# A change to a kernel

A Trainium2 kernel in raw Bass. Each change is traced through the code before it is run; then its result is given, and at the end why.

## The inputs

From the reference program:

~~~python
kernel_name = 'mk_conv_attn_hybrid_d4_conv_nchw128_r4_25f6aa'
~~~

The reference program's inputs, by name, type and shape:

~~~text
x: float32 [16, 32, 16, 16]
L0_conv_w_theta: float32 [4, 32]
L0_conv_w_phi: float32 [4, 32]
L0_conv_w_g: float32 [16, 32]
L0_conv_w_o: float32 [32, 16]
L0_conv_gamma: float32 [1]
L1_conv_gamma: float32 [32]
L1_conv_beta: float32 [32]
L1_conv_W_in: float32 [128, 32]
L1_conv_conv_w: float32 [64, 1, 4]
L1_conv_conv_b: float32 [64]
L1_conv_W_x: float32 [34, 64]
L1_conv_W_dt: float32 [64, 2]
L1_conv_b_dt: float32 [64]
L1_conv_A_log: float32 [64, 16]
L1_conv_D_skip: float32 [64]
L1_conv_W_out: float32 [32, 64]
L1_conv_W_p: float32 [32, 32]
L1_conv_b_p: float32 [32]
L1_conv_s1: float32 [1]
L1_conv_s2: float32 [1]
L2_attn_Wq: float32 [256, 32]
L2_attn_Wk: float32 [256, 32]
L2_attn_Wv: float32 [256, 32]
L2_attn_Wu: float32 [32, 256]
L2_attn_bu: float32 [32]
L2_ffn_router_w: float32 [32, 8]
L2_ffn_router_b: float32 [8]
L2_ffn_expert_w: float32 [8, 32, 32]
L2_ffn_expert_b: float32 [8, 32]
L3_attn_edge_index: int32 [2, 1048576]
L3_attn_edge_values: float32 [1048576]
L3_attn_positions: float32 [65536, 3]
L3_attn_qkv_w: float32 [32, 96]
L3_attn_qkv_b: float32 [96]
L3_attn_proj_w: float32 [32, 32]
L3_attn_proj_b: float32 [32]
L3_attn_gate_w: float32 [4, 1]
L3_attn_gate_b: float32 [4]
L3_ffn_ffn_w1: float32 [33, 19, 32, 128]
L3_ffn_ffn_b1: float32 [33, 19, 128]
L3_ffn_ffn_w2: float32 [33, 19, 128, 32]
L3_ffn_ffn_b2: float32 [33, 19, 32]
L3_ffn_wq: float32 [33, 19, 32, 32]
L3_ffn_wk: float32 [33, 19, 32, 32]
L3_ffn_wv: float32 [33, 19, 32, 32]
L3_ffn_wo: float32 [33, 19, 32, 32]
L3_ffn_attn_mask: bool [33, 19]
L3_ffn_ffn_mask: bool [33, 19]
~~~

## The kernel

This version passes the check below. Parts that the changes do not touch are left out, as marked.

~~~python
from contextlib import ExitStack
from itertools import islice
import concourse.bass as bass
from concourse import mybir
ALU = mybir.AluOpType
ACT = mybir.ActivationFunctionType
F32 = mybir.dt.float32
BF16 = mybir.dt.bfloat16
I32 = mybir.dt.int32
U32 = mybir.dt.uint32
U8 = mybir.dt.uint8
AX_X = mybir.AxisListType.X
AX_XY = mybir.AxisListType.XY
P = 128
C = 32
G = P // C
J = 4
N = 256
NT = J * N
HALF = 512
# ... lines 21 to 23 left out
def hybrid_kernel(nc, a, out):
    with ExitStack() as ctx:
        def sb(name, shape, dt=F32):
            return ctx.enter_context(nc.sbuf_tensor(name, shape, dt))
        def sem(name):
            return ctx.enter_context(nc.semaphore(name))
        ps = ctx.enter_context(nc.psum_tensor("ps", [P, 8, HALF], F32))
        def bank(k, n=1):
            return ps[:, k:k + n, :].rearrange("p a b -> p (a b)")
# ... lines 33 to 39 left out
        one_col = sb("one_col", [P, 1])
# ... lines 41 to 66 left out
        S = 16
        PARTS = 3
        BC = PARTS * 2 * S
        w_rows = sb("w_rows", [P, 2, 2, S])
        pick_state = sb("pick_state", [BC, S, 2, 64], BF16)
        skip_diag = sb("skip_diag", [P, P])
        late = sb("late", [P, 32 * P])
        parts = late[0:BC, 0:J * HALF].bitcast(BF16)
# ... lines 75 to 78 left out
        def area(at, n):
            return work[:, at * NT:(at + n) * NT]
# ... lines 81 to 92 left out
        TAPS = 4
# ... lines 94 to 97 left out
        u_act = area(5, 4)
        z_act = area(9, 4)
        dt_act = area(13, 4)
        dtu = area(17, 4)
        c_part = [area(1 + k, 1).bitcast(BF16)[:, 0:NT] for k in range(PARTS)]
        minus = sb("minus", [P, P], BF16)
        x1 = sb("x1", [P, J, N + TAPS - 1])
        x2 = sb("x2", [P, J, N + TAPS - 1])
# ... lines 106 to 119 stand in the diff
        rs4 = sb("rs4", [P, J])
        H2 = 8
        WT = N // C
        wq2 = sb("wq2", [C, H2, C])
        wk2 = sb("wk2", [C, H2, C])
        wv2 = sb("wv2", [C, H2, C])
# ... lines 126 to 131 left out
        older, upto, after = band[:, 0, :], band[:, 1, :], band[:, 2, :]
        idle_bf = sb("idle_bf", [P, HALF], BF16)
        zero_bf = sb("zero_bf", [P, P], BF16)
# ... lines 135 to 171 left out
        PLANES = 4
        flat2 = lambda t: t[:, :, :].rearrange("p a b -> p (a b)")
        e_row = [area(9 + 4 * k, 2).bitcast(I32) for k in range(3)] + [flat2(dA).bitcast(I32)]
        e_col = [area(11 + 4 * k, 2).bitcast(I32) for k in range(3)] + [flat2(dBu).bitcast(I32)]
        e_key = [t.bitcast(F32) for t in e_row]
        cand_i = hC[:, 0, 0:SEG].bitcast(U32)
        cand = hC[:, 1, 0:SEG]
        k_a = hC[:, 1, SEG:2 * SEG].bitcast(I32)
        k_b = hC[:, 1, 2 * SEG:3 * SEG].bitcast(I32)
        k_key = hC[:, 1, 3 * SEG:4 * SEG].bitcast(I32)
        seg_bits = b_sb[:, 1, 0:SEG].bitcast(I32)
        top48 = b_sb[:, 1, SEG:SEG + SLOTS]
        d_a = b_sb[:, 1, 320:320 + SLOTS].bitcast(I32)
        d_b = b_sb[:, 1, 384:384 + SLOTS].bitcast(I32)
        d_c = b_sb[:, 1, 448:448 + SLOTS].bitcast(I32)
        d_row = b_sb[:, 1, 512:512 + SLOTS].bitcast(I32)
        d_col = b_sb[:, 1, 576:576 + SLOTS].bitcast(I32)
        d_ok = b_sb[:, 1, 640:640 + SLOTS]
        d_new = b_sb[:, 1, 704:704 + SLOTS]
        d_at = b_sb[:, 1, 960:960 + SLOTS]
        weighed = b_sb[:, 1, 768:768 + PLANES * SLOTS].rearrange("p (s k) -> p s k", k=PLANES)
# ... lines 193 to 195 left out
        g_base = sb("g_base", [P, 2, G])
        halves = lambda t: t.bitcast(BF16).rearrange("p a b -> p (a b)")
        row_hot = [halves(t[:, :, :]).rearrange("p (s r) -> p s r", r=N) for t in (dA, dBu)]
        col_hot = hC[:, 0, 0:SLOTS * C // 2].bitcast(BF16).rearrange("p (s c) -> p s c", c=C)
        plane_hot = [hst[:, k, :].bitcast(BF16).rearrange("p (s k c) -> p s k c", k=PLANES, c=C)
                     for k in range(2)]
        planes = area(22, 1).rearrange("p (g r) -> p g r", g=G)
        turned = area(0, 1).rearrange("p (g r) -> p g r", g=G)
        table_at = area(1, 1)
        g_row = dBu[:, 0, 0:GW].bitcast(I32)
        g_col = dBu[:, 1, 0:GW].bitcast(I32)
        g_x = hC[:, 0, SLOTS * C // 2:SLOTS * C // 2 + GW].bitcast(I32)
        g_u = hC[:, 0, SLOTS * C // 2 + GW:SLOTS * C // 2 + 2 * GW]
        over = sb("over", [P, 2])
        over_i = sb("over_i", [1, 1], I32)
        tab = sb("tab", [P, 2 * C])
        tab_new = sb("tab_new", [P, 2 * C])
# ... lines 213 to 236 left out
        v3 = [flat2(dA), flat2(dBu)]
        vm3 = [flat2(hst), flat2(hC)]
# ... lines 239 to 254 left out
        p4 = area(8, 1)[:, 0:HALF]
        pt4 = area(9, 1)[:, 0:HALF]
        y4 = area(10, 1)
        w4 = area(11, 1)[:, 0:4 * C].rearrange("p (k c) -> p k c", c=C)
        w1_4 = area(11, 1)[:, HALF:HALF + F]
        w2_4 = area(11, 1)[:, HALF + F:HALF + F + C]
        b1_4 = area(11, 1)[:, HALF + F + C:HALF + F + C + 1]
        b2_4 = area(11, 1)[:, HALF + F + C + 8:HALF + F + C + 9]
# ... lines 263 to 304 left out
        rows_sb = sem("rows_sb")
        hot_used = sem("hot_used")
        planes_ps = sem("planes_ps")
        planes_sb = sem("planes_sb")
        planes_t = sem("planes_t")
        turned_sb = sem("turned_sb")
        gen_sb = sem("gen_sb")
        gen_t = sem("gen_t")
        over_sb = sem("over_sb")
        tab_dve = sem("tab_dve")
        gathered = sem("gathered")
# ... lines 316 to 380 left out
        FIRST_PS = dict(theta=1, phi=2, g=3, logits=4, values=6, turned=7, out=9)
        first_sb = sem("first_sb")
        FIRST_SB = dict(theta=1, phi=2, g=3, values=4, exp=5, turned=7)
# ... lines 384 to 406 left out
        dt_parts = sem("dt_parts")
        dt_log = sem("dt_log")
        dt_sb = sem("dt_sb")
        dt_later = sem("dt_later")
        dtu_sb = sem("dtu_sb")
        w_rows_sb = sem("w_rows_sb")
        b_rows_ps = sem("b_rows_ps")
        b_rows_sb = sem("b_rows_sb")
        b_out = sem("b_out")
        b_in = [sem(f"b_in{k}") for k in range(4)]
        part_ps = sem("part_ps")
# ... lines 418 to 425 stand in the diff
        dbu_done = sem("dbu_done")
        scan_done = sem("scan_done")
        hc_done = sem("hc_done")
        gated = sem("gated")
        wp_ps = sem("wp_ps")
# ... lines 431 to 445 left out
        def load_w1():
            over = lambda n, v: bass.AP(v.tensor, v.offset, [[0, n]] + [list(x) for x in v.ap])
            split = lambda n, t: t
            col = lambda v: v.rearrange("(c o) -> c o", o=1)
            for dst, name in ((ln_g, "gamma"), (ln_b, "beta"), (b_p[:, :], "b_p")):
                yield split(G, dst), over(G, col(a["L1_conv_" + name]))
# ... lines 452 to 460 left out
            for dst, name in ((conv_b, "conv_b"), (b_dt, "b_dt"), (d_skip, "D_skip")):
                yield split(2, dst[:, :]), over(2, col(a["L1_conv_" + name]))
            yield split(2, a_log[:, :]), over(2, a["L1_conv_A_log"])
# ... lines 464 to 531 left out
        def hold(eng, s_, value):
            eng.wait_ge(s_, value)
# ... lines 534 to 536 left out
            def link(ins):
                count[0] += 1
                ins.then_inc(chain, 1)
                eng.wait_ge(chain, count[0])
            return link
        def weigh_planes(eng, k, q):
            r = slice(CHUNK * q, CHUNK * (q + 1))
            return eng.tensor_tensor(plane_hot[k],
                                     col_hot[:, r, :].unsqueeze(2).to_broadcast([P, CHUNK, PLANES, C]),
                                     weighed[:, r, :].unsqueeze(3).to_broadcast([P, CHUNK, PLANES, C]),
                                     ALU.mult)
# ... lines 548 to 553 stand in the diff
                         a["x"].rearrange("(j g) c h w -> (g c) j (h w)", g=G)).then_inc(dma_x, 16)
            def load_edges(c):
                for k, dst in ((0, e_row), (1, e_col)):
                    src = a["L3_attn_edge_index"][k, :].rearrange("(p f) -> p f", p=P)
                    sp.dma_start(dst[c], src[:, c * EC:(c + 1) * EC]).then_inc(dma_e[c], 16)
            sp.wait_ge(filled, FILLED["nat"])
# ... lines 560 to 575 left out
            sp.wait_ge(b_rows_sb, 1)
            sp.dma_start(b_dram.rearrange("j m t -> (j m) t"), b_rows).then_inc(b_out, 16)
            for r in range(PARTS):
                sp.wait_ge(part_round, r + 1)
                for j in range(J):
                    sp.dma_start(parts[2 * S * r:2 * S * (r + 1), j * NT:(j + 1) * NT],
                                 c_part[r][2 * S * j:2 * S * (j + 1), :]).then_inc(c_in, 16)
            sp.wait_ge(b_out, 16)
# ... lines 584 to 591 stand in the diff
                    sp.wait_ge(dbu_done, i - 3)
                for v in range(2):
                    sp.dma_start(b_buf[i % 4][64 * v:64 * v + 64, :],
                                 broadcast_rows(b_dram[j, S * v + n, :], 64)).then_inc(b_in[i % 4], 16)
                if i == 4:
                    sp.wait_ge(filled, FILLED["w3"])
# ... lines 598 to 642 left out
        def _(pool):
# ... lines 644 to 646 left out
            nc.gpsimd.memset(zero_bf[:, :], 0.0)
# ... lines 648 to 669 left out
            for k, width in ((0, EF), (1, GW)):
                for g in range(G):
                    nc.gpsimd.memset(g_base[:, k, g:g + 1], float(C * width * g + 1 - ones))
# ... lines 673 to 680 left out
            link(nc.gpsimd.memset(one_col[:, :], 1.0))
# ... lines 682 to 705 left out
            for k in range(2):
                for v in range(2):
                    nc.gpsimd.tensor_scalar(w_rows[:, k, v, :], wx_t[:, 2 + k * S:2 + (k + 1) * S],
# ... lines 709 to 713 left out
            nc.gpsimd.tensor_copy(pick_state[:, :, :, :],
                                  diag[0:BC, :].rearrange("p (v n) -> p n v", v=2).unsqueeze(3)
                                  .to_broadcast([BC, S, 2, 64])).then_inc(w_rows_sb, 1)
# ... lines 717 to 752 left out
            def gather(i, done=gathered):
                nc.gpsimd.indirect_dma_start(
                    out=hit[:, i // C, 0, i % C:i % C + 1], out_offset=None,
                    in_=a["L3_attn_edge_values"].rearrange("(e o) -> e o", o=1),
                    in_offset=bass.IndirectOffsetOnAxis(ap=tab_i[:, i:i + 1], axis=0)).then_inc(done, 16)
            def state_input(i):
                j, n = i // S, i % S
                if i == 0:
                    pool.wait_ge(dtu_sb, 1)
                    pool.wait_ge(hot_used, 2)
                pool.wait_ge(b_in[i % 4], 32 * (i // 4 + 1))
                if i >= 2:
# ... lines 765 to 807 stand in the diff
                        nc.gpsimd.dma_start(dst, src[bass.ds(t, 1), :, :].rearrange(
                            "o p f -> (o p) f")).then_inc(gen_in, 16)
                    pool.wait_ge(gen_done, t + 1)
                    pool.sem_inc(loop_passed, 1)
                pool.wait_ge(tab_dve, 2)
                for i in range(2 * C):
                    gather(i, gathered_again)
# ... lines 815 to 829 left out
                nc.gpsimd.tensor_tensor(dst[:, :, 0:WT - 1, 1, :], src[:, :, 1:, :],
                                        after.unsqueeze(1).unsqueeze(1).to_broadcast([P, G, WT - 1, C]),
                                        ALU.mult).then_inc(p2_sb, 1)
            for u in range(UNITS):
                window_weights(u)
# ... lines 835 to 842 stand in the diff
            pool.wait_ge(hit_sb, 1)
            for k in range(2):
                nc.gpsimd.dma_start(bias_dram[k, :].rearrange("(s p c) -> p s c", s=2, c=C),
                                    hit[:, :, k, :]).then_inc(bias_out, 16)
            pool.wait_ge(bias_out, 32)
# ... lines 848 to 857 left out
        def _(act):
            def edge_floats(c):
                act.wait_ge(dma_e[c], 32)
                last = nc.scalar.activation(e_key[c], e_row[c], ACT.Copy, scale=-65536.0)
                if c > 0:
                    last = nc.scalar.activation(e_col[c].bitcast(F32), e_col[c], ACT.Copy)
# ... lines 864 to 869 left out
            nc.scalar.activation(theta, bank(0, 2), ACT.Copy).then_inc(first_sb, 1)
            act.wait_ge(filled, FILLED["bd"])
            for k, dst, groups in ((0, phi_bd, 2), (1, gp_bd, G)):
                act.wait_ge(pooled, POOLED["g" if k else "phi"])
                for g in range(groups):
                    r = slice(C * g, C * g + C)
                    last = nc.scalar.activation(dst[r, :, g, :], small[r, k, :, :], ACT.Copy)
# ... lines 877 to 879 left out
            nc.scalar.activation(vb, bank(0, 2), ACT.Copy).then_inc(first_sb, 1)
# ... lines 881 to 883 left out
            for h in range(2):
                act.wait_ge(first_ps, FIRST_PS["turned"] + h)
                nc.scalar.activation(pixels(att_t, h), bank(2 * h, 2), ACT.Copy).then_inc(first_sb, 1)
            edge_floats(2)
            n_act = [0]
            def link(ins):
                n_act[0] += 1
                ins.then_inc(act_chain, 1)
                act.wait_ge(act_chain, n_act[0])
# ... lines 893 to 916 left out
            def gate_input(q):
                part, jp = q // 2, q % 2
                dst = (u_act, z_act)[part][:, 2 * jp * NT:2 * (jp + 1) * NT].rearrange("p (j g t) -> p g j t", j=2, g=G)
# ... lines 920 to 932 left out
            def delta_parts(j):
# ... lines 934 to 938 left out
                nc.scalar.activation(dt_act[:, r], pre, ACT.Abs, bias=b_dt[:, :])
                nc.scalar.activation(dtu[:, r], pre, ACT.Relu, bias=b_dt[:, :]).then_inc(dt_parts, 1)
            def delta_log(j):
                r = slice(j * NT, (j + 1) * NT)
                act.wait_ge(dt_parts, j + 1)
                link(nc.scalar.activation(dt_act[:, r], dt_act[:, r], ACT.Exp, scale=-1.0))
                nc.scalar.activation(dt_act[:, r], dt_act[:, r], ACT.Ln, bias=1.0).then_inc(dt_log, 1)
            def round_part(r):
                act.wait_ge(part_ps, r + 1)
                nc.scalar.activation(c_part[r], bank(6, 2), ACT.Copy).then_inc(part_round, 1)
# ... lines 949 to 952 left out
            nc.scalar.activation(b_rows, bank(4, 2), ACT.Copy).then_inc(b_rows_sb, 1)
            round_part(0)
            delta_parts(2)
            round_part(1)
            delta_parts(3)
# ... lines 958 to 993 stand in the diff
            for g in range(G):
                r = slice(C * g, C * g + C)
                nc.scalar.activation(w_km[r, :, r], bank(6)[r, 0:H2 * C].rearrange("p (h c) -> p h c", c=C),
                                     ACT.Copy, scale=float(C) ** -0.5)
            nc.scalar.activation(w_vu[:, :], bank(7)[:, 0:H2 * C], ACT.Copy).then_inc(w2_sb, 1)
            norm_steps(3, eps5)
            def query_heads(h):
                act.wait_ge(qm_ps, h + 1)
                nc.scalar.activation(qm[:, :, h, :], bank(QM_BANK[h], 2).rearrange("p (t q) -> p t q", q=C),
                                     ACT.Copy).then_inc(qm_sb, 1)
            def window_keys(u):
# ... lines 1005 to 1007 left out
                nc.scalar.activation(s2_buf[u % 3].rearrange("p (s k) -> p s k", k=C),
                                     bank(0, 4).rearrange("p (s w k) -> p s w k", w=2, k=C)[:, :, 1, :],
                                     ACT.Copy).then_inc(s2_copied, 1)
# ... lines 1011 to 1026 left out
            nc.scalar.activation(gate_t, bank(0, 2)[0:G * E2, :], ACT.Copy).then_inc(gate_copied, 1)
            norm_steps(5, eps5)
            act.wait_ge(dma_w3, n_w3)
            link(nc.scalar.activation(b_qh[:, :], head_scale[:, :], ACT.Copy, scale=b_q3[:, :]))
# ... lines 1031 to 1041 left out
            for jp in range(2):
# ... lines 1043 to 1045 left out
                for j in (2 * jp, 2 * jp + 1):
                    act.wait_ge(o3_ps, j + 1)
                    nc.scalar.activation(o3[:, j * N:(j + 1) * N], bank(4 * (j % 2))[:, 0:N],
                                         ACT.Copy).then_inc(o3_sb, 1)
# ... lines 1050 to 1054 left out
            with act.Fori(0, ROUNDS) as outer:
                with act.If_ne(active, 0):
                    with act.Fori(0, ROUNDS) as inner:
                        i = outer * ROUNDS + inner
                        with act.If_ne(active, 0):
                            code, attends, feeds = step_flags(act, active)
                            with act.If(attends > 0):
                                hold(act, attn_pe, ATTN_PE * i + 1)
                                nc.scalar.activation(q4, bank(0, 2), ACT.Copy).then_inc(attn_act, 1)
                                hold(act, attn_pe, ATTN_PE * i + 2)
                                nc.scalar.activation(v4.rearrange("p (g t) -> p g t", g=G), ps[:, 4:8, 0:N],
                                                     ACT.Copy).then_inc(attn_act, 1)
# ... lines 1067 to 1075 left out
                                nc.scalar.activation(y4, bank(2, 2), ACT.Copy).then_inc(attn_act, 1)
# ... lines 1077 to 1093 left out
        def _(dve):
# ... lines 1095 to 1098 left out
            def edges(first, end):
                for piece in range(first, end):
# ... lines 1101 to 1224 left out
            def hot_rows(k, q):
                for s_ in range(CHUNK):
                    at = CHUNK * q + s_
                    last = V.tensor_scalar(row_hot[k][:, s_, :], rows_at[:, :], d_at[:, at:at + 1], None,
                                           ALU.is_equal)
                return last
            def table_indices(link):
                link(V.tensor_scalar(tab_i[:, :], tab[:, :], -1.0, 0.0, ALU.add, ALU.max))
                return V.tensor_scalar(hit[:, :, 1, :], tab[:, :].rearrange("p (s c) -> p s c", c=C), 0.0, None,
                                       ALU.is_gt)
            def planes_to_table(dst, base, link, source, room):
                weights = source[:, :, 0:2 * C]
                shares = source[:, :, 2 * C:2 * C * PLANES].rearrange("p g (k c) -> p g k c", c=2 * C)
                inv_i = room[:, 0:G * 2 * C].rearrange("p (g c) -> p g c", g=G).bitcast(I32)
                symbols = room[:, G * 2 * C:G * 2 * C * PLANES].rearrange("p (g k c) -> p g k c", g=G, c=2 * C)
                k3_ = PLANES - 1
                link(V.tensor_scalar(inv_i, weights.bitcast(I32), 23, None, ALU.logical_shift_right))
                link(V.tensor_scalar(inv_i, inv_i, -1, 254, ALU.mult, ALU.add))
                link(V.tensor_scalar(inv_i, inv_i, 23, None, ALU.logical_shift_left))
                link(V.tensor_tensor(symbols, shares, inv_i.bitcast(F32).unsqueeze(2)
                                     .to_broadcast([P, G, k3_, 2 * C]), ALU.mult))
                link(V.tensor_scalar(symbols, symbols, -0.25, float(1 << 23), ALU.add, ALU.add))
                link(V.tensor_scalar(symbols, symbols, -float(1 << 23), None, ALU.add))
                number = symbols[:, :, k3_ - 1, :]
                for k in range(k3_ - 2, -1, -1):
                    link(V.scalar_tensor_tensor(number, number, float(1 << SYMBOL), symbols[:, :, k, :],
                                                ALU.mult, ALU.add))
                link(V.tensor_tensor(number, number, base.unsqueeze(2).to_broadcast([P, G, 2 * C]), ALU.add))
                link(V.scalar_tensor_tensor(number, weights, 0.0, number, ALU.is_gt, ALU.mult))
                return V.tensor_reduce(dst, number.rearrange("p g c -> p c g"), AX_X, ALU.max)
            sort_slots(k_key.bitcast(F32), SLOTS // 8, link)
            link(V.tensor_reduce(over[:, 0:1], cand.rearrange("p (s e) -> p s e", e=8)[:, :, 7:8]
                                 .rearrange("p s e -> p (s e)"), AX_X, ALU.max))
            link(V.tensor_scalar(over[:, 0:1], over[:, 0:1], FAR, None, ALU.add))
            link(V.tensor_reduce(over[:, 1:2], k_key.bitcast(F32), AX_X, ALU.max))
            link(V.tensor_tensor(over[:, 0:1], over[:, 0:1], over[:, 1:2], ALU.max))
            link(V.tensor_scalar(over[:, 0:1], over[:, 0:1], 0.0, None, ALU.is_gt))
            link(V.tensor_scalar(weight[:, :], weight[:, :], 23, None, ALU.logical_shift_left))
            slot_fields(SLOTS, p_base[:, 0:1], link).then_inc(cols_sb, 1)
            dve.wait_ge(cols_sb, 1)
            for q in range(SLOTS // CHUNK):
                if q >= 2:
# ... lines 1267 to 1290 stand in the diff
                r = slice(j * NT, (j + 1) * NT)
                dve.wait_ge(y_ps, S * (j + 1))
                V.tensor_tensor(z_act[:, r], z_act[:, r], bank(6, 2), ALU.mult).then_inc(gated, 1)
            state_scan(0)
            for i in range(J * S):
                j, n = i // S, i % S
# ... lines 1297 to 1314 stand in the diff
            for h in range(2):
                link(norm_half(2, h, xn))
                V.tensor_scalar(xn[:, half(h)], xn[:, half(h)], ln_g, ln_b, ALU.mult,
                                ALU.add).then_inc(normed, 1)
            for h in range(2):
                dve.wait_ge(wp_ps, h + 1)
                V.scalar_tensor_tensor(X[:, half(h)], bank(4 + h), b_p[:, :], X[:, half(h)], ALU.add,
                                       ALU.add).then_inc(x_new, 1)
# ... lines 1323 to 1331 stand in the diff
                        inside[0] += 1
                        ins.then_inc(gen_chain, 1)
                        dve.wait_ge(gen_chain, GEN * t + inside[0])
                        dve.sem_inc(loop_passed, 1)
                    dve.wait_ge(gen_in, 32 * t + 32)
                    glink(V.tensor_tensor(g_x, g_row, g_col, ALU.bitwise_xor))
                    glink(V.scalar_tensor_tensor(g_u, g_x, 8.0, g_row, ALU.mult, ALU.max))
                    glink(V.scalar_tensor_tensor(k_b[:, 0:GW], g_row, float(C), g_x, ALU.mult, ALU.add))
                    glink(V.tensor_scalar(k_b[:, 0:GW], k_b[:, 0:GW], CELLS - 1, 13, ALU.bitwise_and,
                                          ALU.logical_shift_left))
                    glink(V.tensor_copy(k_a[:, 0:GW], rows_at[:, 0:GW]))
                    glink(V.tensor_tensor(k_b[:, 0:GW], k_b[:, 0:GW], k_a[:, 0:GW], ALU.bitwise_or))
                    glink(V.tensor_scalar(k_a[:, 0:GW], g_u, float(N), -1.0, ALU.is_lt, ALU.mult))
                    glink(V.tensor_scalar(k_b[:, 0:GW], k_b[:, 0:GW], 1 << 30, None, ALU.bitwise_or))
                    glink(V.tensor_tensor(k_key[:, 0:GW], k_b[:, 0:GW], k_a[:, 0:GW], ALU.bitwise_and))
                    sort_slots(k_key[:, 0:GW].bitcast(F32), GW // 8, glink)
                    glink(slot_fields(GW, p_base[:, 1:2], glink))
# ... lines 1349 to 1357 stand in the diff
                    assert inside[0] == GEN, inside[0]
                table_indices(flink).then_inc(tab_dve, 1)
            def norm(k):
                for h in range(2):
                    norm_half(k, h, xn).then_inc(normed, 1)
# ... lines 1363 to 1413 left out
            def bias_and_gates():
                dve.wait_ge(bias_in, 16 * 2 * H3)
                dg = diag[:, :].unsqueeze(1).to_broadcast([P, BL, C])
                link(V.memset(wgt[:, :, C:KN], 1.0))
                link(V.memset(msk[:, :, C:KN], 1.0))
                link(V.tensor_tensor(gate3[:, :, :], wgt[:, :, 0:C], dg, ALU.mult))
                link(V.tensor_tensor(wgt[:, :, 0:C], wgt[:, :, 0:C], gate3[:, :, :], ALU.subtract))
                link(V.tensor_tensor(wgt[:, :, 0:C], wgt[:, :, 0:C], dg, ALU.add))
                link(V.tensor_tensor(msk[:, :, 0:C], msk[:, :, 0:C], dg, ALU.max))
                dve.wait_ge(dma_w3, n_w3)
                link(V.tensor_scalar(gate3[:, :, :], wgt[:, :, 0:C], gate_w3[:, :], gate_b3[:, :], ALU.mult,
                                     ALU.add))
                link(V.tensor_tensor(gate3[:, :, :], gate3[:, :, :], msk[:, :, 0:C], ALU.mult))
                link(V.tensor_tensor(node_gate[:, 0:1], gate_w3[:, :], gate_b3[:, :], ALU.add))
                link(V.tensor_scalar(node_gate[:, 0:1], node_gate[:, 0:1], 1.0 / C, None, ALU.mult))
                link(V.tensor_scalar(gate3[:, :, :], gate3[:, :, :], node_gate[:, 0:1], None, ALU.add))
                link(V.tensor_scalar(flat3(msk), flat3(msk), -1.0, 1e30, ALU.add, ALU.mult))
                spread_g = lambda t: t[:, :, :].unsqueeze(2).to_broadcast([P, BL, G, KN])
                link(V.tensor_tensor(added, spread_g(msk), spread_g(wgt), ALU.add))
# ... lines 1433 to 1449 left out
            pick(sel_b, lg[:, :, :], top1)
            link(V.tensor_tensor(sel_a[:, :, :], sel_a[:, :, :], sel_b[:, :, :], ALU.add))
            link(V.tensor_tensor(gate[:, :, :], gate[:, :, :], sel_a[:, :, :], ALU.mult))
            link(V.tensor_reduce(top1[:, :], gate[:, :, :], AX_X, ALU.add))
            link(V.reciprocal(top1[:, :], top1[:, :]))
# ... lines 1455 to 1460 stand in the diff
                w = gate[:, G * t:G * t + G, :].unsqueeze(3)
                V.tensor_tensor(mix[t % 2].rearrange("p (e g c) -> p g e c", e=E2, g=G),
                                bank(4 + 2 * (t % 2), 2).rearrange("p (g e c) -> p g e c", g=G, c=C),
                                w.to_broadcast([P, G, E2, C]), ALU.mult).then_inc(ex_sb, 1)
# ... lines 1465 to 1471 stand in the diff
            keys_ps = bank(6, 2).rearrange("p (s k) -> p s k", k=C)
            link(V.tensor_reduce(mx3[:, 0, :], keys_ps, AX_X, ALU.add))
            for g in range(G):
                r = slice(C * g, C * g + C)
                V.tensor_scalar(k3[r, :, g, 0:C], keys_ps[r, :, :], b_k3[r, :], None, ALU.add)
# ... lines 1477 to 1482 left out
            def block_scores(j):
# ... lines 1484 to 1487 left out
                V.tensor_tensor(two(s3[k]), ps[:, 4 * k:4 * k + 4, 0:2 * G * KN],
# ... lines 1489 to 1618 left out
        def _(pe):
            T = nc.tensor
            def keep_warm(count, k):
                for _ in range(count):
                    T.matmul(bank(k), zero_bf[:, :], idle_bf[:, :], start=True, stop=True, skip_group_check=True)
            def both_halves(k, weight, src):
                for h in range(2):
                    last = T.matmul(bank(k + h), weight, src[:, h * HALF:(h + 1) * HALF],
# ... lines 1627 to 1629 left out
            keep_warm(12, 7)
# ... lines 1631 to 1634 left out
            keep_warm(4, 5)
# ... lines 1636 to 1655 left out
            keep_warm(12, 3)
# ... lines 1657 to 1668 left out
            for j in range(J):
                if j % 2 == 0:
                    pe.wait_ge(first_sb, FIRST_SB["turned"] + j // 2)
# ... lines 1672 to 1678 left out
            keep_warm(18, 7)
# ... lines 1680 to 1694 left out
            def input_taps(q):
                part, jp = q // 2, q % 2
                for k in range(TAPS if part == 0 else 1):
                    for v, src, w in ((0, x1, w_in1), (1, x2, w_in2)):
                        for g in range(G):
                            r = slice(C * g, C * g + C)
                            first = k if part == 0 else TAPS - 1
                            last = T.matmul(bank(4 * (1 - jp) + g)[64 * v:64 * v + 64, :],
                                            w_taps[r, v, k, :] if part == 0 else w[r, 64:128],
                                            src[r, 2 * jp:2 * jp + 2, first:first + N], start=(k == 0),
# ... lines 1705 to 1709 left out
                if q < 2:
                    pe.wait_ge(x12, q + 1)
                    pe.wait_ge(x2_sb, q + 1)
                else:
                    pe.wait_ge(uz_sb, q - 1)
                input_taps(q)
# ... lines 1716 to 1722 stand in the diff
            def put_chunk(k, ends):
# ... lines 1724 to 1730 stand in the diff
            def turn_planes():
# ... lines 1732 to 1738 stand in the diff
            for j in range(J):
                if j % 2 == 0:
                    pe.wait_ge(uz_sb, UZ["z"] + j // 2)
                both_halves((4, 6, 0, 2)[j], w_dt[:, :], u_act[:, j * NT:(j + 1) * NT]).then_inc(dt_ps, 1)
            def state_rows(k, at):
                for h in range(2):
                    for j in range(J):
                        last = T.matmul(bank(at + h)[2 * S * j:2 * S * (j + 1), :],
                                        w_rows[:, k, :, :].rearrange("p v n -> p (v n)"),
                                        u_act[:, j * NT + h * HALF:j * NT + (h + 1) * HALF], start=True,
                                        stop=(k == 0), skip_group_check=True)
                return last
            def part_left(r):
                pe.wait_ge(part_round, r)
                for h in range(2):
                    last = T.matmul(bank(6 + h), minus[:, :], c_part[r - 1][:, half(h)], start=False,
                                    stop=r == PARTS - 1, skip_group_check=True)
                last.then_inc(part_ps, 1)
            pe.wait_ge(dt_parts, 1)
            state_rows(0, 4).then_inc(b_rows_ps, 1)
            pe.wait_ge(dt_parts, 2)
            state_rows(1, 6).then_inc(part_ps, 1)
# ... lines 1761 to 1769 stand in the diff
                ends = q == SLOTS // CHUNK - 1
                put_chunk(q % 2, ends).then_inc(planes_ps if ends else hot_used, 1)
            for q in range(SLOTS // CHUNK):
                take_chunk(q)
            pe.wait_ge(planes_sb, 1)
            turn_planes().then_inc(planes_t, 1)
            def spread_c(i):
                j, n = i // S, i % S
                if i == 0:
                    pe.wait_ge(c_in, 16 * PARTS * J)
                    pe.wait_ge(turned_sb, 1)
                for h in range(2):
                    last = T.matmul(bank(2 + h), pick_state[:, n, :, :].rearrange("p v i -> p (v i)"),
                                    parts[:, j * NT + h * HALF:j * NT + (h + 1) * HALF],
                                    start=True, stop=True)
                last.then_inc(c_ps, 1)
            def add_state(i):
                j, n = i // S, i % S
                if n == 0:
                    if j > 0:
                        pe.wait_ge(gated, j)
                    for h in range(2):
                        T.matmul(bank(6 + h), skip_diag[:, :],
# ... lines 1793 to 1800 stand in the diff
            for i in range(J * S):
                if i >= 1:
                    pe.wait_ge(hc_done, i)
                spread_c(i)
                if i >= 1:
                    add_state(i - 1)
            pe.wait_ge(scan_done, J * S - 1)
# ... lines 1808 to 1811 left out
            add_state(J * S - 1)
# ... lines 1813 to 1832 left out
            def stream_norm(k, news, free):
# ... lines 1834 to 1836 left out
                keep_warm(1, free)
# ... lines 1838 to 1840 left out
                keep_warm(6, free)
            pe.wait_ge(over_sb, 1)
            more = pe.value_load(over_i[0:1, 0:1], min_val=0, max_val=P)
            with pe.If(more > 0):
                pe.wait_ge(w2_sb, 1)
                with pe.Fori(0, EDGES // (P * GW)) as t:
# ... lines 1847 to 1850 left out
                    pe.wait_ge(gen_sb, t + 1)
# ... lines 1852 to 1865 left out
            def clear_outputs():
                pe.wait_ge(qm_sb, H2)
                for k in range(2):
                    T.matmul(bank(6 + k), zero_bf[:, :], idle_bf[:, :], start=True, stop=False,
                             skip_group_check=True)
            def unit(u):
                return u // J, u % J
            def unit_scores(u):
                hg, j = unit(u)
                if u == 0:
# ... lines 1876 to 1883 stand in the diff
                        last = T.matmul(bank(g)[:, 2 * C * m:2 * C * m + 2 * C],
                                        qm[r, j * WT + m, 4 * hg:4 * hg + 4, :].rearrange("p h q -> p (h q)"),
                                        xpad[r, j, m * C:m * C + 2 * C], start=True, stop=True)
                last.then_inc(s2_ps, 1)
            def unit_values(u, pair):
# ... lines 1889 to 1949 left out
            for t in range(TT):
# ... lines 1951 to 1954 left out
                for k in range(2):
                    o = bank(4 + 2 * (t % 2) + k)
                    last = T.matmul(o, xn[:, t * P:t * P + P], ebd[:, k * HALF:(k + 1) * HALF], start=True,
# ... lines 1958 to 1974 left out
            for jp in range(2):
# ... lines 1976 to 1978 left out
                for g in range(G):
                    last = T.matmul(bank(4 * jp + g), w_v3[C * g:C * g + C, :, :].rearrange("p h c -> p (h c)"),
                                    xn[C * g:C * g + C, jp * HALF:(jp + 1) * HALF], start=True, stop=True)
# ... lines 1982 to 2017 left out
            def per_batch(k, weight, src):
                for g in range(G):
                    r = slice(C * g, C * g + C)
                    for h in range(2):
                        last = T.matmul(bank(k + h)[r, :], weight[r, :], src[r, h * HALF:(h + 1) * HALF],
# ... lines 2023 to 2028 left out
            with pe.Fori(0, ROUNDS) as outer:
                with pe.If_ne(active, 0):
                    with pe.Fori(0, ROUNDS) as inner:
                        i = outer * ROUNDS + inner
                        with pe.If_ne(active, 0):
# ... lines 2034 to 2073 left out
                            with pe.If(feeds > 0):
                                keep_warm(4, 7)
# ... lines 2076 to 2078 left out
                                for g in range(G):
                                    r = slice(C * g, C * g + C)
                                    for h in range(2):
                                        last = T.matmul(bank(2 * g + h), w1_4[r, :], h4[r, h * HALF:(h + 1) * HALF],
# ... lines 2083 to 2085 left out
                                for g in (0, 2, 1, 3):
# ... lines 2087 to 2090 left out
                                    for h in range(2):
                                        last = T.matmul(bank(h)[C * g:C * g + C, :], w2_4,
                                                        hid[:, g * NT + h * HALF:g * NT + (h + 1) * HALF],
                                                        start=True, stop=True)
                                last.then_inc(ffn_pe, 1)
                                keep_warm(8, 7)
# ... lines 2097 to 2129 left out
~~~

## The check

Each version is built for the chip and then run in the instruction-level simulator with its race detector on. The run must end, and the outputs must be finite and agree with the reference within bounds. A version can fail by a data race, a semaphore race, a deadlock, NaN or inf, wrong values, a read of memory that it has not written, or a refusal by the build. The simulator fills memory that was never written with NaN and refuses most reads of bytes that still belong to an earlier tile. The race detector takes semaphore waits and drains, with what follows from them, as order. Queue order serves between TensorE's matmuls and transposes, except in the row-tile case below; on another engine it does not order a compute instruction's write after an earlier compute instruction's read, whatever the distance. It also counts as data races, when nothing orders them, two engines on one PSUM bank and 32-partition quadrant, reads included; two matmuls from different row tiles of one tiling mode into one bank and quadrant; and two Pool instructions in which different Q7 cores both read or both write the same 16 partitions, the cores being counted from each operand's start partition. A wait on an engine's compute instruction covers its earlier compute instructions. Most reads of SBUF or PSUM bytes last written under another tensor's name are refused, padding included.

## Change 1, to the kernel above

~~~diff
--- before.py
+++ after.py
@@ -106,14 +106,11 @@
         dA = sb("dA", [P, 2, NT])
         dBu = sb("dBu", [P, 2, NT])
         hst = sb("hst", [P, 2, NT])
-        h_buf = [hst[:, 0, :], hst[:, 1, :], area(22, 1)]
+        h_buf = [hst[:, 1, :], hst[:, 0, :], area(22, 1)]
         hC = sb("hC", [P, 2, NT])
         b_sb = sb("b_sb", [P, 2, NT])
-        b_buf = [b_sb[:, 0, :], b_sb[:, 1, :], dA[:, 0, :], dA[:, 1, :]]
+        b_buf = [b_sb[:, 0, :], area(4, 1), dA[:, 0, :], dA[:, 1, :]]
         b_rows = area(0, 1)
-        DVE_COLS = (848, 848, 848, 704)
-        c_sb = [area(4, 1)[:, k * 320:(k + 1) * 320] for k in range(3)]
-        EARLY = 20
         b_dram = nc.dram_tensor("b_rows_all", [J, 2 * S, NT], F32, kind="Internal").ap()
         bn6 = sb("bn6", [P, J, 6])
         bn2 = sb("bn2", [P, J, 2])
@@ -418,8 +415,6 @@
         part_round = sem("part_round")
         c_in = sem("c_in")
         c_ps = sem("c_ps")
-        c_copied = sem("c_copied")
-        hc_pool = sem("hc_pool")
         y_ps = sem("y_ps")
         dA_zero = sem("dA_zero")
         dA_sb = sem("dA_sb")
@@ -548,6 +543,9 @@
         def half(h):
             return slice(h * HALF, (h + 1) * HALF)
         dA_ps = [bank(0, 2), bank(4, 2)]
+        PLANE_BANK = (2, 3, 6, 7)
+        def in_banks(first, end):
+            return ps[:, :, :].rearrange("p (a b) n -> p a b n", b=4)[:, :, 2:4, first:end]
         @block.sync
         def _(sp):
             sp.dma_start(X[:, :].rearrange("p (j n) -> p j n", j=J),
@@ -584,8 +582,6 @@
             late_weights = load_w3()
             for i in range(J * S):
                 j, n = i // S, i % S
-                if i == 1:
-                    sp.wait_ge(rows_sb, 3)
                 if i == 2:
                     sp.wait_ge(planes_ps, 1)
                 if i >= 4:
@@ -765,43 +761,38 @@
                     pool.wait_ge(scan_done, i - 1)
                 nc.gpsimd.tensor_tensor(dBu[:, i % 2, :], dtu[:, j * NT:(j + 1) * NT], b_buf[i % 4],
                                         ALU.mult).then_inc(dbu_done, 1)
-            def state_share(i):
-                pool.wait_ge(scan_done, i + 1)
-                pool.wait_ge(c_copied, i + 1)
-                if i >= 2:
-                    pool.wait_ge(y_ps, i - 1)
-                cols = DVE_COLS[i // S]
-                nc.gpsimd.tensor_tensor(hC[:, i % 2, cols:], h_buf[i % 3][:, cols:], c_sb[i % 3][:, 0:NT - cols],
-                                        ALU.mult).then_inc(hc_pool, 1)
             def later_delta(j, quarter):
                 r = slice(j * NT + quarter * N, j * NT + (quarter + 1) * N)
                 pool.wait_ge(dt_log, j + 1)
                 nc.gpsimd.tensor_tensor(dt_act[:, r], dt_act[:, r], dtu[:, r], ALU.add).then_inc(dt_later, 1)
                 pool.wait_ge(dt_later, 4 * (j - 1) + quarter + 1)
                 link(nc.gpsimd.tensor_tensor(dtu[:, r], dt_act[:, r], u_act[:, r], ALU.mult))
+            issued = []
             state_input(0)
             state_input(1)
             for i in range(J * S):
                 if i + 2 < J * S:
                     state_input(i + 2)
-                state_share(i)
                 j, n = i // S, i % S
+                if j < J - 1 and n % 3 and n < (16 if j == 0 else 14) or j == J - 1 or (j, n) == (0, 15):
+                    if j > 0 or n >= 4:
+                        if not issued:
+                            pool.wait_ge(tab_dve, 1)
+                        gather(len(issued))
+                        issued.append(i)
                 if j + 1 < J and n % 3 == 0 and n < 12:
                     later_delta(j + 1, n // 3)
             assert J * S == 2 * C
-            pool.wait_ge(tab_dve, 1)
             nc.gpsimd.memset(xpad[:, :, 0:C], 0.0).then_inc(filled, 1)
-            for i in range(EARLY // 4):
+            for i in range(len(issued), 2 * C):
                 gather(i)
             pool.wait_ge(x_new, 2 * 2)
             nc.gpsimd.memset(eb_bd, 0.0)
             nc.gpsimd.memset(e_bd, 0.0).then_inc(filled, 1)
-            for i in range(EARLY // 4, EARLY):
-                gather(i)
             pool.wait_ge(over_sb, 1)
             more = pool.value_load(over_i[0:1, 0:1], min_val=0, max_val=P)
             with pool.If(more > 0):
-                pool.wait_ge(gathered, 16 * EARLY)
+                pool.wait_ge(gathered, 16 * 2 * C)
                 with pool.Fori(0, EDGES // (P * GW)) as t:
                     for k, dst in ((0, g_row), (1, g_col)):
                         src = a["L3_attn_edge_index"][k, :].rearrange("(t p f) -> t p f", p=P, f=GW)
@@ -835,8 +826,6 @@
                 if u >= 1:
                     window_bands(u - 1)
             window_bands(UNITS - 1)
-            for i in range(EARLY, 2 * C):
-                gather(i)
             pool.wait_ge(gathered, 16 * 2 * C)
             nc.gpsimd.tensor_tensor(hit[:, :, 0, :], hit[:, :, 0, :], hit[:, :, 1, :],
                                     ALU.mult).then_inc(hit_sb, 1)
@@ -958,36 +947,30 @@
             round_part(2)
             for j in range(1, J):
                 delta_log(j)
-            act.wait_ge(planes_ps, 1)
-            nc.scalar.activation(planes, ps[:, 0:4, 0:N], ACT.Copy).then_inc(planes_sb, 1)
-            act.wait_ge(b_out, 16)
-            act.wait_ge(planes_t, 1)
-            act.wait_ge(over_sb, 1)
-            nc.scalar.activation(turned, ps[:, 0:4, 0:N], ACT.Copy).then_inc(turned_sb, 1)
-            def state_out(i):
-                act.wait_ge(c_ps, i + 1)
-                if i >= 3:
-                    act.wait_ge(hc_pool, i - 2)
-                cols = DVE_COLS[i // S]
-                nc.scalar.activation(c_sb[i % 3][:, 0:NT - cols], bank(2, 2)[:, cols:],
-                                     ACT.Copy).then_inc(c_copied, 1)
-            for i in range(J * S):
+            def state_decay(i):
                 j, n = i // S, i % S
                 if i == 0:
                     act.wait_ge(dA_zero, 1)
-                if i >= 2:
-                    act.wait_ge(scan_done, i - 1)
-                if i == 0:
                     act.wait_ge(dt_sb, 1)
                 elif n == 0:
                     act.wait_ge(dt_later, 4 * j)
+                if i >= 2:
+                    act.wait_ge(scan_done, i - 1)
                 src = dt_act[:, j * NT:(j + 1) * NT].rearrange("p (b t) -> p b t", t=N)
                 dst = dA_ps[i % 2].rearrange("p (b t) -> p b t", t=N)
                 nc.scalar.activation(dst[:, :, 1:], src[:, :, 1:], ACT.Exp,
                                      scale=a_neg[:, n:n + 1]).then_inc(dA_sb, 1)
-                if i >= 1:
-                    state_out(i - 1)
-            state_out(J * S - 1)
+            state_decay(0)
+            state_decay(1)
+            act.wait_ge(planes_ps, 1)
+            nc.scalar.activation(planes.rearrange("p (a g) r -> p a g r", a=2), in_banks(0, N),
+                                 ACT.Copy).then_inc(planes_sb, 1)
+            act.wait_ge(b_out, 16)
+            act.wait_ge(planes_t, 1)
+            nc.scalar.activation(turned.rearrange("p (a g) r -> p a g r", a=2), in_banks(0, N),
+                                 ACT.Copy).then_inc(turned_sb, 1)
+            for i in range(2, J * S):
+                state_decay(i)
             norm_steps(2, eps5)
             act.wait_ge(w2_ps, 1)
             act.wait_ge(filled, FILLED["w2"])
@@ -1267,24 +1250,25 @@
                     dve.wait_ge(hot_used, q - 1)
                 weigh_planes(V, q % 2, q)
                 hot_rows(q % 2, q).then_inc(rows_sb, 1)
-            dve.wait_ge(dt_log, 1)
-            V.tensor_tensor(dt_act[:, 0:NT], dt_act[:, 0:NT], dtu[:, 0:NT], ALU.add).then_inc(dt_sb, 1)
-            dve.wait_ge(dt_sb, 1)
-            V.tensor_tensor(dtu[:, 0:NT], dt_act[:, 0:NT], u_act[:, 0:NT], ALU.mult).then_inc(dtu_sb, 1)
-            dve.wait_ge(planes_t, 1)
-            V.tensor_copy(over_i[:, :], bank(0)[0:1, HALF - 1:HALF]).then_inc(over_sb, 1)
-            dve.wait_ge(part_round, PARTS)
-            dve.wait_ge(b_rows_sb, 1)
-            dve.wait_ge(turned_sb, 1)
-            V.memset(dA_ps[0][:, 0:NT:N], 0.0)
-            V.memset(dA_ps[1][:, 0:NT:N], 0.0).then_inc(dA_zero, 1)
+                if q == 0:
+                    dve.wait_ge(dt_log, 1)
+                    V.tensor_tensor(dt_act[:, 0:NT], dt_act[:, 0:NT], dtu[:, 0:NT], ALU.add).then_inc(dt_sb, 1)
+                    dve.wait_ge(dt_sb, 1)
+                    V.tensor_tensor(dtu[:, 0:NT], dt_act[:, 0:NT], u_act[:, 0:NT], ALU.mult).then_inc(dtu_sb, 1)
+                    dve.wait_ge(dt_parts, J)
+                    dve.wait_ge(b_rows_sb, 1)
+                    V.memset(dA_ps[0][:, 0:NT:N], 0.0)
+                    V.memset(dA_ps[1][:, 0:NT:N], 0.0).then_inc(dA_zero, 1)
             def state_scan(i):
                 k = i % 2
                 dve.wait_ge(dbu_done, i + 1)
                 dve.wait_ge(dA_sb, i + 1)
+                if i == 1:
+                    dve.wait_ge(planes_ps, 1)
+                if i == 2:
+                    dve.wait_ge(planes_t, 1)
                 if i >= 3:
                     dve.wait_ge(hc_done, i - 2)
-                    dve.wait_ge(hc_pool, i - 2)
                 V.tensor_tensor_scan(h_buf[i % 3], dA_ps[k], dBu[:, k, :], 0.0, ALU.mult,
                                      ALU.add).then_inc(scan_done, 1)
             def gate_group(j):
@@ -1297,18 +1281,19 @@
                 k = i % 2
                 if i + 1 < J * S:
                     state_scan(i + 1)
+                if i == 0:
+                    V.tensor_copy(over_i[:, :], bank(7)[0:1, HALF - 1:HALF]).then_inc(over_sb, 1)
                 dve.wait_ge(scan_done, i + 1)
-                dve.wait_ge(c_copied, i + 1)
+                dve.wait_ge(c_ps, i + 1)
                 if i >= 2:
                     dve.wait_ge(y_ps, i - 1)
-                cols = DVE_COLS[j]
-                V.tensor_tensor(hC[:, k, 0:cols], h_buf[i % 3][:, 0:cols], bank(2, 2)[:, 0:cols],
-                                ALU.mult).then_inc(hc_done, 1)
+                V.tensor_tensor(hC[:, k, :], h_buf[i % 3], bank(2, 2), ALU.mult).then_inc(hc_done, 1)
+                if i == 1:
+                    dve.wait_ge(turned_sb, 1)
+                    link(planes_to_table(tab[:, :], g_base[:, 0, :], link, turned, table_at))
+                    table_indices(link).then_inc(tab_dve, 1)
                 if n == 0 and j > 0:
                     gate_group(j - 1)
-            dve.wait_ge(turned_sb, 1)
-            link(planes_to_table(tab[:, :], g_base[:, 0, :], link, turned, table_at))
-            table_indices(link).then_inc(tab_dve, 1)
             gate_group(J - 1)
             dve.wait_ge(dma_w2, n_w2)
             V.transpose(wu_t[:, :], wu_nat[:, :]).then_inc(wu_ready, 1)
@@ -1323,9 +1308,9 @@
             more = dve.value_load(over_i[0:1, 0:1], min_val=0, max_val=P)
             with dve.If(more > 0):
                 flink = chained(dve, gen_frame)
-                dve.wait_ge(gathered, 16 * EARLY)
+                dve.wait_ge(gathered, 16 * 2 * C)
                 flink(V.memset(tab[:, :], 0.0))
-                GEN = 44
+                GEN = 45
                 with dve.Fori(0, EDGES // (P * GW)) as t:
                     inside = [0]
                     def glink(ins):
@@ -1349,9 +1334,10 @@
                     hot_rows(0, 0)
                     weigh_planes(V, 0, 0).then_inc(gen_slots, 1)
                     dve.wait_ge(gen_ps, t + 1)
-                    V.tensor_copy(planes, ps[:, 0:4, 0:N]).then_inc(gen_sb, 1)
+                    V.tensor_copy(planes.rearrange("p (a g) r -> p a g r", a=2), in_banks(0, N)).then_inc(gen_sb, 1)
                     dve.wait_ge(gen_t, t + 1)
-                    glink(planes_to_table(tab_new[:, :], g_base[:, 1, :], glink, ps[:, 0:4, :], hC[:, 1, :]))
+                    glink(V.tensor_copy(turned.rearrange("p (a g) r -> p a g r", a=2), in_banks(0, N)))
+                    glink(planes_to_table(tab_new[:, :], g_base[:, 1, :], glink, turned, table_at))
                     glink(V.tensor_tensor(tab[:, :], tab[:, :], tab_new[:, :], ALU.max))
                     glink(V.tensor_scalar(g_base[:, 1, :], g_base[:, 1, :], float(P * GW), None, ALU.add))
                     dve.sem_inc(gen_done, 1)
@@ -1455,6 +1441,8 @@
             V.tensor_tensor(gate[:, :, :], gate[:, :, :], wide8(top1), ALU.mult).then_inc(gate_sb, 1)
             dve.wait_ge(gate_sb, 1)
             for t in range(TT):
+                if t == 4:
+                    bias_and_gates()
                 dve.wait_ge(ex_ps, t + 1)
                 if t >= 2:
                     dve.wait_ge(y2_part, t - 1)
@@ -1465,7 +1453,6 @@
             dve.wait_ge(y2_part, TT)
             for h in range(2):
                 V.tensor_tensor(X[:, half(h)], X[:, half(h)], bank(2 + h), ALU.add).then_inc(x_new, 1)
-            bias_and_gates()
             norm(5)
             dve.wait_ge(qkv3_ps, 1)
             dve.wait_ge(filled, FILLED["k3"])
@@ -1716,7 +1703,7 @@
             def clear_planes():
                 for g in range(G):
                     r = slice(C * g, C * g + C)
-                    last = T.matmul(bank(g)[:, 0:2 * P], zero_bf[r, :],
+                    last = T.matmul(bank(PLANE_BANK[g])[:, 0:2 * P], zero_bf[r, :],
                                     zero_bf[r, :].unsqueeze(1).to_broadcast([C, 2, P]), start=True,
                                     stop=False, skip_group_check=True)
                 return last
@@ -1724,7 +1711,7 @@
                 for s_ in range(CHUNK):
                     for g in range(G):
                         r = slice(C * g, C * g + C)
-                        last = T.matmul(bank(g)[:, 0:N], plane_hot[k][r, s_, :, :].rearrange("p k c -> p (k c)"),
+                        last = T.matmul(bank(PLANE_BANK[g])[:, 0:N], plane_hot[k][r, s_, :, :].rearrange("p k c -> p (k c)"),
                                         row_hot[k][r, s_, :], start=False, stop=(ends and s_ == CHUNK - 1),
                                         skip_group_check=True)
                 return last
@@ -1732,7 +1719,7 @@
                 for g in range(G):
                     for h in range(2):
                         last = T.transpose(
-                            bank(g)[:, 0:2 * P].rearrange("p (k h c) -> p k h c", h=2, c=C)[:, :, h, :],
+                            bank(PLANE_BANK[g])[:, 0:2 * P].rearrange("p (k h c) -> p k h c", h=2, c=C)[:, :, h, :],
                             planes[:, g, h * P:(h + 1) * P], ident[:, :])
                 return last
             pe.wait_ge(w_rows_sb, 1)
@@ -1761,9 +1748,10 @@
             for r in range(1, PARTS):
                 part_left(r)
             pe.wait_ge(dt_parts, J)
+            pe.wait_ge(part_round, PARTS)
             clear_planes()
             pe.wait_ge(cols_sb, 1)
-            T.matmul(bank(0)[0:1, HALF - 1:HALF], over[:, 0:1], one_col[:, :], start=True, stop=True,
+            T.matmul(bank(7)[0:1, HALF - 1:HALF], over[:, 0:1], one_col[:, :], start=True, stop=True,
                      skip_group_check=True)
             def take_chunk(q):
                 pe.wait_ge(rows_sb, q + 1)
@@ -1793,8 +1781,6 @@
                                  u_act[:, j * NT + h * HALF:j * NT + (h + 1) * HALF], start=True, stop=False)
                 pe.wait_ge(hc_done, i + 1)
                 for h in range(2):
-                    if h == 1:
-                        pe.wait_ge(hc_pool, i + 1)
                     last = T.matmul(bank(6 + h), ident[:, :], hC[:, i % 2, h * HALF:(h + 1) * HALF],
                                     start=False, stop=(n == S - 1))
                 last.then_inc(y_ps, 1)
@@ -1876,8 +1862,6 @@
                     pe.wait_ge(qm_sb, 4)
                 else:
                     pe.wait_ge(s2_read, u)
-                for g in range(G):
-                    keep_warm(1, g)
                 for m in range(WT):
                     for g in range(G):
                         r = slice(C * g, C * g + C)
~~~

### Trace

1. The hunks in the diff's order.
 - `h_buf` swaps its hst halves. `b_buf[1]` moves from b_sb[:, 1] to area(4, 1). `DVE_COLS`, `c_sb` and `EARLY` go.
 - Semaphores `c_copied` and `hc_pool` go.
 - `PLANE_BANK = (2, 3, 6, 7)` and `in_banks` are new.
 - SP loses its `rows_sb` 3 wait at i == 1.
 - Pool loses `state_share` and issues gathers inside the state loop; the rare branch waits for all 64 gathers.
 - ACT runs `state_decay(0)` and `(1)` before the plane copies, and drops its `over_sb` wait and `state_out`.
 - DVE does delta and the zero memsets after chunk 0, reads the overflow flag from bank 7 at i == 0, multiplies whole hC rows, and makes the table at i == 1.
 - The rare branch gets one more link (GEN 45) and copies planes through `turned`.
 - `bias_and_gates()` moves to t == 4.
 - PE puts planes in banks 2, 3, 6, 7 and the flag in bank 7, adds a `part_round` wait, and drops the `hc_pool` wait and a keep_warm in `unit_scores`.

2. Sizes. `row_hot` has 2·1024 fp32 = 4096 bf16 = 16 slots of 256, so CHUNK is 16. `weighed` ends before column 960, so 4·SLOTS is at most 192, and SLOTS is 48, as `top48` suggests. That makes three chunks, which matches the removed wait for `rows_sb` 3. Chunks 0 and 2 use hst[:, 0] and dA, and chunk 1 uses hst[:, 1] and dBu. `hot_used` reaches 2 after chunk 1; chunk 2 raises `planes_ps`.

3. Does an h buffer overwrite live plane data? Scan 0 writes hst[:, 1], the chunk 1 buffer. It waits `dbu_done` 1, and Pool produced that after `pool.wait_ge(hot_used, 2)`. Scan 1 writes hst[:, 0], behind `if i == 1: dve.wait_ge(planes_ps, 1)`. Scan 2 writes area(22), which is `planes`, behind `planes_t`, after PE has read it. All three close.

4. Is `b_buf[1]` safe in area(4, 1)? The removed SP wait protected `weighed` and `d_at` in b_sb[:, 1], which this DMA no longer touches. c_part ends at area 3 and u_act starts at area 5. Earlier users of area 4 stand in lines left out; nothing printed collides. The dA buffers for i = 2 and 3 still follow `planes_ps`.

5. Zero columns in the dA banks. DVE memsets banks 0 and 4 pairs after `dt_parts` J and `b_rows_sb`. The delta products used banks 4, 6, 0, 2 and b_rows used 4 and 5, so every ACT read of 0, 1, 4, 5 precedes. The planes no longer live there, so ACT may fill them early: `state_decay(0)` waits `dA_zero` and `dt_sb`. This closes.

6. PE plane banks. `clear_planes` starts banks 2, 3, 6, 7 after `dt_parts` J (bank 2 pair read) and `part_round` 3 (bank 6 pair read). The flag matmul with start=True clears bits in bank 7, quadrant 0. The data there is already zero, so the next start=False write overwrites zeros. The Trainium skill's PSUM page says first_mm clears bits rather than data, so no value is lost.

7. Deadlock? DVE after chunk 0 waits `dt_log` 1, `dt_parts` 4 and `b_rows_sb`. In the printed lines ACT reaches these without any plane event. PE reaches chunk 0 after `part_round` 3, also ACT work. No printed cycle results.

8. The flag read. DVE's old lines were `dve.wait_ge(planes_t, 1)`, then the copy of bank 0 and `over_sb`; ACT then waited `over_sb` before reading the banks for `turned`. PE, ACT and DVE were ordered on that bank. Now the copy is `V.tensor_copy(over_i[:, :], bank(7)[0:1, HALF - 1:HALF])` at i == 0. Which waits stand before it? At i == 0, `state_scan(0)` has run and `state_scan(1)` has just been issued. Their waits are `dbu_done` 1 and 2, `dA_sb` 1 and 2, and `planes_ps` 1. The `planes_t` wait is in `state_scan(2)`, called at i == 1, later in the queue.

9. Could one of those waits carry more? `dA_sb` 2 comes from `state_decay(1)`, which ACT issues before its `planes_ps` wait. `dbu_done` 2 comes from `state_input(1)`, which waits `b_in[1]`; SP raises that after `b_out`, with no plane event. So before the copy DVE knows only that chunk 2 has finished.

10. What else uses bank 7 after `planes_ps`? ACT copies `in_banks(0, N)`, banks 2, 3, 6, 7 on all 128 partitions, right after the same `planes_ps` 1. PE then waits `planes_sb` and its g = 3 transposes write `bank(PLANE_BANK[3])`, bank 7, on all partitions. ACT reads it once more for `turned`. None of them waits `over_sb` now. DVE reads partition 0 of bank 7, quadrant 0. Column 511 against columns 0 to 255 makes no difference: the skill's PSUM page states that two engines on one bank and quadrant collide whatever the address, reads against reads included. DVE's read is unordered with ACT's first copy, PE's transposes and ACT's second copy.

11. Is the later side ordered? `add_state(0)` overwrites bank 7 only after `hc_done` 1, which follows the copy in DVE's queue. That side closes; the earlier side stays open.

12. Remaining places. `table_at` is area 1, holding c_part[0]; DVE writes it at i == 1 after `c_ps` 1, and PE issued that after `c_in` 192, so the DMAs have read it. The i == 1 table waits `turned_sb`. Pool's gathers wait `tab_dve` 1 and number 9 + 9 + 9 + 16 = 43, with 21 left for the tail. The added rare-branch glink accounts for 45 against 44. `bias_and_gates` rests on lines partly left out.

13. Forecast: values may come out right and no wait is circular, but step 10's bank 7 accesses by DVE, ACT and PE have no order on any schedule. The race detector should report a PSUM bank conflict first.

Verdict before the run: it fails with a data race (chance of passing: 8 in 100).

### Result

The version failed with a data race.

~~~text
PsumBankConflict: PSUM bank conflict (core 0): DVE READ(ps) and the earlier Activation READ(ps) both use PSUM bank 7, partitions 0-31, and nothing orders them: the earlier instruction is Activation instruction #78 and engine DVE is only synchronized with Activation instructions through #77.
Prior Instruction I-1556 : ACT Activation wait:S[planes_ps]>=1 out=[dt.float32@work_set+22528:[[23552, 128], [1, 1024]]] in=[dt.float32@ps_set+1024:[[4096, 128], [2048, 2], [512, 2], [1, 256]], 0, 1, 0] func=ActivationFunctionType.Copy  update:S[planes_sb]++1
Current Instruction I-2371 : DVE TensorCopy out=[dt.int32@over_i_set:[[1, 1], [1, 1]]] in=[dt.float32@ps_set+4095:[[4096, 1], [1, 1]]]  update:S[over_sb]++1
~~~

## Trying a fix

Steps 8 to 10 found this. DVE I-2371 reads `bank(7)[0:1, HALF - 1:HALF]`; the earlier ACT I-1556, instruction #78, is the first `in_banks` copy, and DVE has covered ACT only through #77. The read needs `turned_sb` 1 first, yet must stay ahead of `hc_done` 1.

~~~diff
--- before.py
+++ after.py
@@ -1283,4 +1283,5 @@
                     state_scan(i + 1)
                 if i == 0:
+                    dve.wait_ge(turned_sb, 1)
                     V.tensor_copy(over_i[:, :], bank(7)[0:1, HALF - 1:HALF]).then_inc(over_sb, 1)
                 dve.wait_ge(scan_done, i + 1)
~~~

`turned_sb` 1 covers both ACT copies and, through `planes_t`, PE's transposes. PE's next write to bank 7 is in `add_state(0)`, behind `hc_done` 1, which follows the read. ACT reaches `turned_sb` without needing scan 2 or a product, so no cycle arises, and column 511 is untouched meanwhile. The remaining risk is a hidden fault in the moved `bias_and_gates`, area 4 or the gathers, whose neighbours are partly left out. Chance of passing: 77 in 100.

The patched version passed the check.

The run confirms that the order on bank 7 is closed and that no fault hidden behind it stops the check; the patched version was not run on a chip. It cures the fault. DVE's flag copy gives up its overlap with the plane copies and transposes, while the product after it already waited `c_ps` 1, which follows `turned_sb`. The `turned_sb` wait at i == 1 now repeats the new one.

## Why change 1 failed

The passing kernel held its bank 0 copy behind `dve.wait_ge(planes_t, 1)`, and ACT's second copy behind `act.wait_ge(over_sb, 1)`. The change dropped the second and left the first to `state_scan(2)`, behind the flag copy in DVE's queue.

The deciding rule, two engines on one bank and quadrant, reads included, stands in the Trainium skill's PSUM page. That page measures ScalarE-read against VectorE-read raising `PSUM_COLLISION` with mostly wrong data, even on different columns. A chip is exposed wherever the accesses overlap in time.

The trace in hindsight. Steps 8 to 10 decided it, and the run bears out their count of the waits before the flag copy.

Recounted: 16 slots per chunk, three chunks, `c_in` 192, and 9 + 9 + 9 + 16 = 43 gathers with 21 left all hold.

Those steps also named PE's transposes and ACT's second copy as unordered with the flag read. The message names only the first copy; the patched version orders all three through `turned_sb`, and step 11 gave the later limit that it keeps.

Step 4 and `bias_and_gates` in step 12 rested partly on left-out lines. The passing run found no fault in either.

To carry over. When a change moves a PSUM access to another bank or to another place in its queue, list every access that other engines make to that bank and quadrant, reads and other columns too. Then find the wait that orders it against each of them, since a semaphore that releases two readers orders both after its producer but not against each other.
